# A change to a kernel

A Trainium2 kernel in raw Bass. Each change is traced through the code before it is run; then its result is given, and at the end why.

## The inputs

From the reference program:

~~~python
kernel_name = 'mk_conv_seq_d2_conv_nchw384_r2_936206'
~~~

The reference program's inputs, by name, type and shape:

~~~text
x: float32 [32, 192, 32, 32]
L0_conv_qkv_w: float32 [192, 576]
L0_conv_qkv_b: float32 [576]
L0_conv_proj_w: float32 [192, 192]
L0_conv_proj_b: float32 [192]
L0_conv_rel_bias: float32 [225, 12]
L0_conv_norm1_g: float32 [192]
L0_conv_norm1_b: float32 [192]
L0_conv_norm2_g: float32 [192]
L0_conv_norm2_b: float32 [192]
L0_conv_fc1_w: float32 [192, 768]
L0_conv_fc1_b: float32 [768]
L0_conv_fc2_w: float32 [768, 192]
L0_conv_fc2_b: float32 [192]
L1_conv_gamma1: float32 [192]
L1_conv_beta1: float32 [192]
L1_conv_w_qkv: float32 [192, 576]
L1_conv_b_qkv: float32 [576]
L1_conv_w_proj: float32 [192, 192]
L1_conv_b_proj: float32 [192]
L1_conv_gamma2: float32 [192]
L1_conv_beta2: float32 [192]
L1_conv_w_fc1: float32 [192, 768]
L1_conv_b_fc1: float32 [768]
L1_conv_w_fc2: float32 [768, 192]
L1_conv_b_fc2: float32 [192]
~~~

## The kernel

This version passes the check below. Parts that the changes do not touch are left out, as marked.

~~~python
from contextlib import ExitStack
import concourse.bass as bass
from concourse import mybir
F32 = mybir.dt.float32
F16 = mybir.dt.float16
BF16 = mybir.dt.bfloat16
ALU = mybir.AluOpType
ACT = mybir.ActivationFunctionType
AX = mybir.AxisListType
IMAGES, C, SIDE = 32, 192, 32
HEADS, HD = 12, 16
PAIRS = HEADS // 2
WS, SHIFT = 8, 4
WIN = WS * WS
TOK = 2 * WIN
TILES = SIDE * SIDE // TOK
LAYERS = 2
STEPS = LAYERS * TILES
GROUP = 4
PHASES = STEPS // GROUP
HID = 4 * C
HC = HID // 128
CB = 64
WSCALE = 64.0
UNSCALE = 1.0 / WSCALE
QSCALE = HD ** -0.5
VW = HD + 1
CREDIT = 4
FIRST, LAST = 4, 4 + STEPS
EPS = 1e-5
KINDS = 4
REGIONS = 4
def visit(n):
    layer, group = ((1, 1), (0, 1), (1, 0), (0, 0))[n // GROUP % PHASES]
    return layer, group * GROUP + n % GROUP
def visit_in_layer(n):
    layer, _ = visit(n)
    return (n + (0 if layer else GROUP)) // (2 * GROUP) * GROUP + n % GROUP
def mlp_phase(s):
    return (s - FIRST) // GROUP - 1, (s - FIRST) % GROUP
def window_pieces(t):
    i, jp = t // 2, t % 2
    rows = [(0, WS, WS * i + SHIFT)] if i < 3 else [(0, SHIFT, SIDE - SHIFT), (SHIFT, SHIFT, 0)]
    cols = [(0, 2, 0, WS, SHIFT)] if jp == 0 else [
        (0, 1, 0, WS, 2 * WS + SHIFT), (1, 1, 0, SHIFT, SIDE - SHIFT), (1, 1, SHIFT, SHIFT, 0)]
    return [(w0, nw, r0, nr, c0, nc, row, col) for r0, nr, row in rows for w0, nw, c0, nc, col in cols]
def box_pairs(t, tile_view, image_view):
    tv = tile_view.rearrange("p k (w r c) -> p k w r c", w=2, r=WS)
    iv = image_view.rearrange("p k (r c) -> p k r c", r=SIDE)
    out = []
    for w0, nw, r0, nr, c0, nc, row, col in window_pieces(t):
        if nw == 2:
            for k in range(2):
                out.append((tv[:, k, :, r0:r0 + nr, :],
                            iv[:, k, row:row + nr, col:col + 2 * WS].rearrange("p r (w c) -> p w r c", w=2)))
        else:
            out.append((tv[:, :, w0, r0:r0 + nr, c0:c0 + nc], iv[:, :, row:row + nr, col:col + nc]))
    return out
def swin_program(nc, x, layers, rel_bias, ident_in, q_mask_in, k_mask_in, out):
    H2 = C // 2
    with ExitStack() as ctx:
        def sb(name, shape, dt):
            return ctx.enter_context(nc.sbuf_tensor(name, shape, dt))
        def sem(name):
            return ctx.enter_context(nc.semaphore(name))
        banks = [ctx.enter_context(nc.psum_tensor(f"bank{i}", [128, 512], F32)) for i in range(4)]
        ps_s = ctx.enter_context(nc.psum_tensor("ps_s", [128, 2, 512], F32))
        ps_t = ctx.enter_context(nc.psum_tensor("ps_t", [128, 2, 512], F32))
        ps_tr, ps_o, ps_qk, ps_v = banks
        ps_t16 = [ps_t[:, i, :].bitcast(F16) for i in range(2)]
        ident = sb("ident", [128, 128], F32)
        ident16 = sb("ident16", [128, 128], F16)
        pair_ident = sb("pair_ident", [128, 128], F16)
# ... lines 74 to 86 left out
        w_qkv = [sb(f"w_qkv{l}", [128, 5, 3 * C], F16) for l in range(LAYERS)]
# ... lines 88 to 91 left out
        b_qk = [sb(f"b_qk{l}", [128, 2 * C], F16) for l in range(LAYERS)]
# ... lines 93 to 108 left out
        spare = sb("spare", [1, 1], F32)
        xn = sb("xn", [128, 2, 2, C], F32)
        xs = sb("xs", [128, 2, 2, 2, C], F16)
        xt = sb("xt", [128, 2, 3, TOK], F16)
        ht = sb("ht", [128, 2, 3, GROUP * TOK], F16)
        qk = sb("qk", [128, 2, 2 * HEADS, 4, HD], F16)
        qt = sb("qt", [128, 2, PAIRS, TOK], F16)
        kt = sb("kt", [128, 2, PAIRS, TOK], F16)
        v_blk = sb("v_blk", [128, 2, 2, PAIRS, 2, 2, VW], F16)
        smax = sb("smax", [128, 2, 2, PAIRS], BF16)
        p_tok = sb("p_tok", [128, 2, PAIRS, 2, WIN], F32)
# ... lines 120 to 133 left out
        tables = sem("tables")
        pool_chain = sem("pool_chain")
        COUNT = {name: STEPS for name in (
            "bn1a bn1 ln1a ln1b ln1 bias1 hi1 lo1 qk_mm v_mm mask_set qk_hi qk_lo v_hi v_lo tqk q_evac "
            "k_evac s_mm max_done shift exp_done tp p_hi p_lo pv o_evac inv_done o_norm o_hi o_lo "
            "pr resid1 bn2a bn2 ln2a ln2b ln2 bias2 hi2 lo2 fc2 resid2").split()}
        AHEAD = dict.fromkeys(COUNT, GROUP)
        COUNT |= {name: PHASES * HC for name in ("fc1", "gelu", "h_hi", "h_lo")}
        AHEAD |= {name: HC for name in ("fc1", "gelu", "h_hi", "h_lo")}
        COUNT |= {name: TILES for name in ("xtr", "x_in", "otr", "y_ready")}
        AHEAD |= {name: 0 for name in ("xtr", "x_in", "otr", "y_ready")}
        COUNT["exp_loaded"], AHEAD["exp_loaded"] = PHASES, 1
        S = {name: sem(name) for name in COUNT}
        LANDED = {name: [sem(f"{name}_even"), sem(f"{name}_odd")] for name in ("xt_in", "ht_in", "ot_in")}
        x_loaded = sem("x_loaded")
        x_ordered = sem("x_ordered")
        y_stored = sem("y_stored")
        def when(eng, it, name, n):
            eng.wait_ge(S[name], it * COUNT[name] + (n + 1 + AHEAD[name] + CREDIT))
        def landed(eng, it, name, n):
            eng.wait_ge(LANDED[name][n % 2], it * (8 * STEPS) + 16 * ((n + GROUP) // 2 + 1 + CREDIT))
        def stream(n, which):
            layer, t = visit(n)
            return x_tok[:, t, :] if layer else (x_new, x_mid)[which][:, t % GROUP, :]
        def run(eng, slot):
            for s in range(-2 * GROUP, FIRST):
                slot(0, s, lambda n: n >= -GROUP)
            with eng.Fori(0, IMAGES) as it:
                for s in range(FIRST, LAST):
                    slot(it, s, lambda n: True)
            for s in range(LAST, STEPS + GROUP + 8):
                slot(IMAGES - 1, s, lambda n: n < STEPS + GROUP)
        def v_places(n, par, w, part):
            src = ps_v[w * WIN:(w + 1) * WIN, 0:C].rearrange("p (g a d) -> p g a d", a=2, d=HD)[:, :, par]
            return src, v_blk[par * 64:par * 64 + 64, n % 2, part, :, par, w, 0:HD]
        block = ctx.enter_context(nc.Block())
        A, B = slice(0, 128), slice(128, C)
        @block.sync
        def _(sp):
# ... lines 173 to 176 left out
            def column(v, a, n):
                return v[a:a + n].rearrange("(c a) -> c a", a=1)
            def norm_columns(l, i, v):
                for dst, src in ((cols[:, l, i, 0:1], column(v, 0, 128)), (cols[0:CB, l, i, 1:2], column(v, 128, CB)),
                                 (cols[CB:128, l, i, 1:2], column(v, 0, CB)), (cols[:, l, i, 2:3], column(v, CB, 128))):
                    sp.dma_start(dst, src).then_inc(norm_in[l], 16)
            def weight_rows(j, v, n):
                for dst, src in ((stage[:, j % 2, 0, 0:n], v[0:128, :]), (stage[0:CB, j % 2, 1, 0:n], v[128:C, :]),
                                 (stage[CB:128, j % 2, 1, 0:n], v[0:CB, :]), (stage[:, j % 2, 2, 0:n], v[CB:C, :])):
                    sp.dma_start(dst, src).then_inc(w_in[j], 16)
# ... lines 187 to 221 left out
            def load(image):
                sp.dma_start(x_img[:, :, :], x[image].rearrange("(k p) h w -> p k (h w)", k=2)).then_inc(x_loaded, 16)
            def store(image):
                sp.dma_start(out[image].rearrange("(k p) h w -> p k (h w)", k=2), y_img[:, :, :])\
                    .then_inc(y_stored, 16)
            sp.wait_ge(x_ordered, 2)
            load(1)
            def slot(it, s, live):
                def ge(name, n):
                    when(sp, it, name, n)
                def norm1_turn(n):
                    ge("lo1", n)
                    ge("v_mm", n - 2)
                    sp.dma_start_transpose(xt[:, n % 2], xs[:, 0, n % 2].rearrange("p a c -> p (a c)"))\
                        .then_inc(LANDED["xt_in"][n % 2], 16)
                def norm2_turn(n):
                    ge("lo2", n)
                    if n >= 0:
                        ge("fc1", (n // GROUP - 2) * HC + HC - 1)
                    tok = slice((n % GROUP) * TOK, (n % GROUP + 1) * TOK)
                    sp.dma_start_transpose(ht[:, n // GROUP % 2, :, tok], xs[:, 1, n % 2].rearrange("p a c -> p (a c)"))\
                        .then_inc(LANDED["ht_in"][n % 2], 16)
                def o_turn(n):
                    ge("o_lo", n)
                    ge("pr", n - 2)
                    sp.dma_start_transpose(ot[:, n % 2], os[:, n % 2].rearrange("p a c -> p (a c)"))\
                        .then_inc(LANDED["ot_in"][n % 2], 16)
                if live(s - 4):
                    norm2_turn(s - 4)
                if live(s + 2):
                    norm1_turn(s + 2)
                if live(s - 2):
                    o_turn(s - 2)
                if s == 12:
                    ge("y_ready", GROUP - 1)
                    store(sp.snap((it + IMAGES - 1) % IMAGES))
                if s == 14:
                    sp.wait_ge(x_ordered, 2 * it + 4)
                    load(sp.snap((it + 2) % IMAGES))
            run(sp, slot)
            when(sp, IMAGES - 1, "y_ready", TILES + GROUP - 1)
            store(IMAGES - 1)
            sp.wait_ge(y_stored, 16 * (IMAGES + 1))
            sp.wait_ge(x_loaded, 16 * (IMAGES + 2))
        W_DMAS = [9, 4, 5, 1]
        @block.tensor
        def _(pe):
            mm = nc.tensor.matmul
            for name in ("qk_mm", "v_mm", "tqk", "s_mm", "shift", "tp", "pv", "pr", "fc1", "fc2",
                         "xtr", "otr"):
                pe.sem_inc(S[name], CREDIT)
            for l in range(LAYERS):
                sA1, sB1 = cols[:, l, 1, 0:1], cols[0:CB, l, 1, 1:2]
                sA2, sB2 = cols[:, l, 3, 0:1], cols[0:CB, l, 3, 1:2]
                pe.wait_ge(norm_in[l], 16 * 16)
                pe.wait_ge(w_in[4 * l], 16 * W_DMAS[0])
                pe.wait_ge(made, 1 + 4 * l)
                mm(ps_qk[0:1, 0:2 * C], sA1, stage[:, 0, 0, 0:2 * C], start=True, stop=False)
                mm(ps_qk[0:1, 0:2 * C], sB1, stage[0:CB, 0, 1, 0:2 * C], start=False, stop=True)
# ... lines 281 to 299 left out
            def slot(it, s, live):
                def ge(name, n):
                    when(pe, it, name, n)
                def take_tr(reader, n):
                    ge(*tr_reader)
                    tr_reader[:] = [reader, n]
                def contract(dst, w, blocks, n0, n1, bias=None):
                    for i, (blk, part) in enumerate(((0, 0), (0, 3), (2, 2), (1, 1), (1, 4))):
                        last = mm(dst, blocks[:, blk, :], w[:, part, n0:n1], start=(i == 0), stop=(i == 4 and bias is None))
                    if bias is not None:
                        last = mm(dst, bias_rows[:, :], bias[:, :], start=False, stop=True)
                    return last
                def x_transpose(n):
                    layer, t = visit(n)
                    take_tr("x_in", visit_in_layer(n))
                    if s == FIRST + GROUP:
                        ge("y_ready", -1)
                    if t % GROUP == 0:
                        pe.wait_ge(x_ordered, 2 * (it + (n + GROUP) // STEPS) + t // GROUP + 1)
                    for k in range(2):
                        last = nc.tensor.transpose(ps_tr[:, k * H2:(k + 1) * H2], x_win[:, k, t * TOK:(t + 1) * TOK],
                                                   ident[0:H2, 0:H2])
                    last.then_inc(S["xtr"], 1)
                def qk_product(n):
                    layer, t = visit(n)
                    ge("resid1", n - 4)
                    landed(pe, it, "xt_in", n)
                    contract(ps_qk[:, 0:2 * C], w_qkv[layer], xt[:, n % 2], 0, 2 * C, b_qk[layer])\
                        .then_inc(S["qk_mm"], 1)
                def v_product(n):
                    layer, t = visit(n)
                    if in_v is not None:
                        ge("resid2", in_v)
                    else:
                        ge("v_lo", n - 1)
                    contract(ps_v[:, 0:C], w_qkv[layer], xt[:, n % 2], 2 * C, 3 * C)\
                        .then_inc(S["v_mm"], 1)
                def qk_transpose(n):
                    ge("p_lo", n - 2)
                    ge("qk_lo", n)
                    ge("mask_set", n)
                    for qk_half in range(2):
                        for g in range(PAIRS):
                            h = qk_half * HEADS + 2 * g
                            last = nc.tensor.transpose(ps_t16[qk_half][:, g * TOK:(g + 1) * TOK],
                                                       qk[:, n % 2, h:h + 2].rearrange("p h s d -> p (h s d)"),
                                                       ident16[:, :])
                    last.then_inc(S["tqk"], 1)
                def scores(n):
                    layer, t = visit(n)
                    p, place = mlp_phase(n)
                    if place == 0 and p >= -1:
                        ge("gelu", p * HC + HC - 1)
                    ge("exp_done", n - 1)
                    ge("q_evac", n)
                    ge("k_evac", n)
                    if layer == 0:
                        for par in range(2):
                            mm(ps_s[:, par, 0:PAIRS * WIN], pair_ident[:, :], bias_tab[:, par, :, :],
                               start=True, stop=False, skip_group_check=True)
                    else:
                        pe.nop(nofuse=True)
                    for g in range(PAIRS):
                        for w in range(2):
                            for par in range(2):
                                rows = slice(par * 64, par * 64 + 64)
                                tok = slice(w * WIN, (w + 1) * WIN)
                                last = mm(ps_s[w * WIN:(w + 1) * WIN, par, g * WIN:(g + 1) * WIN],
                                          qt[rows, n % 2, g, tok], kt[rows, n % 2, g, tok],
                                          start=(layer == 1 and g == 0), stop=False, skip_group_check=True)
                    last.then_inc(S["s_mm"], 1)
                def shift_scores(n):
                    ge("max_done", n)
                    for par in range(2):
                        last = mm(ps_s[:, par, 0:PAIRS * WIN].rearrange("p (g k) -> p g k", g=PAIRS), neg_ident[:, :],
                                  smax[:, n % 2, par, :].unsqueeze(2).broadcast_to([128, PAIRS, WIN]),
                                  start=False, stop=True, skip_group_check=True)
                    last.then_inc(S["shift"], 1)
                def p_transpose(n):
                    if not live(n + 1):
                        ge("p_lo", n - 1)
                    ge("exp_done", n)
                    for g in range(PAIRS):
                        last = nc.tensor.transpose(ps_t[:, g // 3, (g % 3) * TOK:(g % 3 + 1) * TOK],
                                                   p_tok[:, n % 2, g].rearrange("p a k -> p (a k)"), ident[:, :])
                    last.then_inc(S["tp"], 1)
                def pv_product(n):
                    q, at = mlp_phase(s - 1)
                    if q >= -1 and at == 1:
                        ge("resid2", q * GROUP + 1)
                    ge("o_evac", n - 1)
                    ge("v_lo", n)
                    ge("p_lo", n)
                    for g in range(PAIRS):
                        for i, (ps, vs) in enumerate(((0, 0), (0, 1), (1, 0))):
                            last = mm(ps_o[:, g * 4 * VW:(g + 1) * 4 * VW], pt[:, n % 2, ps, g, :],
                                      v_blk[:, n % 2, vs, g].rearrange("p a w d -> p (a w d)"),
                                      start=(i == 0), stop=(i == 2))
                    last.then_inc(S["pv"], 1)
                def projection(n):
                    layer, t = visit(n)
                    if live(n + 3):
                        ge("qk_lo", n + 3)
                    else:
                        ge("resid1", n - 1)
                    landed(pe, it, "ot_in", n)
                    contract(ps_qk[:, 0:C], w_proj[layer], ot[:, n % 2], 0, C)\
                        .then_inc(S["pr"], 1)
                def hidden(m):
                    layer, _ = visit(p * GROUP)
                    u = p * HC + m
                    if m == 0:
                        for n in (p * GROUP + GROUP - 2, p * GROUP + GROUP - 1):
                            landed(pe, it, "ht_in", n)
                        ge("exp_done", min(s - 1, end))
                    if m >= 2:
                        ge("gelu", u - 2)
                    for i, (part, blk) in enumerate(((0, 0), (3, 0), (2, 2), (1, 1), (4, 1))):
                        last = mm(ps_s[:, u % 2, :], w_fc1[layer][:, part, m * 128:(m + 1) * 128],
                                  ht[:, p % 2, blk, :], start=(i == 0), stop=(i == 4))
                    last.then_inc(S["fc1"], 1)
                def mlp_out(n, bank):
                    layer, t = visit(n)
                    tok = slice((t % GROUP) * TOK, (t % GROUP + 1) * TOK)
                    if n % GROUP == 0:
                        ge("h_lo", p * HC + HC - 1)
                    for m in range(HC):
                        for i, (hs, ws) in enumerate(((0, 0), (0, 1), (1, 0))):
                            last = mm(bank[:, 0:C], hid16[:, hs, m, tok], w_fc2[layer][:, ws, m, :],
                                      start=(m == 0 and i == 0), stop=(m == HC - 1 and i == 2))
                    last.then_inc(S["fc2"], 1)
                def y_transpose(n):
                    layer, t = visit(n)
                    take_tr("y_ready", visit_in_layer(n))
                    ge("resid2", n)
                    for k in range(2):
                        last = nc.tensor.transpose(ps_tr[0:H2, k * TOK:(k + 1) * TOK], x_tok[:, t, k * H2:(k + 1) * H2],
                                                   ident[:, :])
                    last.then_inc(S["otr"], 1)
# ... lines 439 to 442 left out
                in_v = p * GROUP + (0, 0, 2, 3)[place] if out_slot else None
                last_block = out_slot and visit(p * GROUP)[0] == 1
                x_due = live(s + 4) and visit(s + 4)[0] == 0
                if live(s):
                    qk_product(s)
                if hid_slot:
                    hidden(0)
                    hidden(1)
# ... lines 451 to 454 left out
                    mlp_out(in_v, ps_v)
                    if last_block and place == 2:
                        y_transpose(p * GROUP + 1)
                if live(s):
                    qk_transpose(s)
                if live(s - 2) and not hid_slot:
                    pv_product(s - 2)
                if hid_slot:
# ... lines 463 to 484 left out
        @block.scalar
        def _(act):
            copy = nc.scalar.activation
            for name in ("x_in", "qk_hi", "v_hi", "k_evac", "exp_done", "p_hi", "o_evac",
                         "hi2", "gelu", "y_ready", "exp_loaded"):
                act.sem_inc(S[name], CREDIT)
            act.wait_ge(made, 1 + 4 * LAYERS)
            def slot(it, s, live):
                def ge(name, n):
                    when(act, it, name, n)
                def x_evac(n):
                    ge("xtr", visit_in_layer(n))
                    copy(stream(n, 0), ps_tr[:, 0:C], ACT.Copy).then_inc(S["x_in"], 1)
                def norm2_hi(n):
                    ge("ln2", n)
                    landed(act, it, "ht_in", n - 2)
                    copy(xs[:, 1, n % 2, 0, :], xn[:, 1, n % 2, :], ACT.Copy).then_inc(S["hi2"], 1)
                def qk_hi(n):
                    ge("qk_mm", n)
                    for i, places in enumerate((slice(0, 2), slice(0, 3, 2))):
                        src = ps_qk[:, i * C:(i + 1) * C].rearrange("p (h d) -> p h d", d=HD).unsqueeze(2)
                        last = copy(qk[:, n % 2, i * HEADS:(i + 1) * HEADS, places, :],
                                    src.broadcast_to([128, HEADS, 2, HD]), ACT.Copy, scale=UNSCALE)
                    last.then_inc(S["qk_hi"], 1)
                def v_hi(n):
                    ge("v_mm", n)
                    for par in range(2):
                        for w in range(2):
                            src, dst = v_places(n, par, w, 0)
                            last = copy(dst, src, ACT.Copy, scale=UNSCALE)
                    last.then_inc(S["v_hi"], 1)
                def k_evac(n):
                    ge("tqk", n)
                    copy(kt[:, n % 2].rearrange("p g t -> p (g t)"), ps_t16[1][:, 0:PAIRS * TOK], ACT.Copy)\
                        .then_inc(S["k_evac"], 1)
                def exp(n):
                    ge("shift", n)
                    nc.scalar.activation(p_tok[:, n % 2].rearrange("p g a k -> p a g k"),
                                         ps_s[:, :, 0:PAIRS * WIN].rearrange("p a (g k) -> p a g k", g=PAIRS),
                                         ACT.Exp).then_inc(S["exp_done"], 1)
                def p_hi(n):
                    ge("tp", n)
                    copy(pt[:, n % 2, 0].rearrange("p (b g) t -> p b (g t)", b=2), ps_t[:, :, 0:3 * TOK], ACT.Copy)\
                        .then_inc(S["p_hi"], 1)
                def o_evac(n):
                    ge("pv", n)
                    ge("o_hi", n - 2)
                    for w in range(2):
                        rows = slice(w * WIN, (w + 1) * WIN)
                        src = ps_o[rows, 0:4 * PAIRS * VW].rearrange("p (h w d) -> p h w d", w=2, d=VW)[:, :, w]
                        last = copy(o_raw[rows, n % 2], src, ACT.Copy)
                    last.then_inc(S["o_evac"], 1)
                def gelu(m):
                    layer, _ = visit(p * GROUP)
                    u = p * HC + m
                    ge("fc1", u)
                    ge("h_lo", u - 2)
                    nc.scalar.activation(hid[:, u % 2, :], ps_s[:, u % 2, :], ACT.Gelu, bias=b_fc1[layer][:, m:m + 1],
                                         scale=UNSCALE).then_inc(S["gelu"], 1)
                def load_exp():
                    ge("exp_loaded", p - 1)
                    nc.scalar.activation(spare[:, :], half[0:1, :], ACT.Exp).then_inc(S["exp_loaded"], 1)
                def y_evac(n):
                    layer, t = visit(n)
                    ge("otr", visit_in_layer(n))
                    if t == 0:
                        act.wait_ge(y_stored, it * 16 + 16)
                    tile = ps_tr[0:H2, 0:2 * TOK].rearrange("p (k t) -> p k t", k=2)
                    for win, img in box_pairs(t, tile, y_img[:, :, :]):
                        last = copy(img, win, ACT.Copy)
                    last.then_inc(S["y_ready"], 1)
                p, place = mlp_phase(s)
                mlp = p >= -1
                hid_slot = mlp and place == 0
                last_block = mlp and place and visit(p * GROUP)[0] == 1
                x_due = live(s + 4) and visit(s + 4)[0] == 0
                if live(s):
                    qk_hi(s)
                if hid_slot:
                    gelu(0)
                if live(s - 4) and hid_slot:
                    norm2_hi(s - 4)
                if last_block and place == 2:
                    y_evac(p * GROUP + 1)
                if hid_slot:
                    gelu(1)
                if live(s):
                    k_evac(s)
                if hid_slot:
                    gelu(2)
                if live(s - 2) and not hid_slot:
# ... lines 576 to 597 left out
        @block.vector
        def _(dve):
            v = nc.vector
            for name in ("bn1a", "bn1", "qk_lo", "v_lo", "q_evac", "max_done", "p_lo", "inv_done",
                         "resid1", "bn2a", "bn2", "lo2", "h_lo", "resid2"):
                dve.sem_inc(S[name], CREDIT)
            steps = [0]
            def link(ins):
                steps[0] += 1
                ins.then_inc(dve_chain, 1)
                dve.wait_ge(dve_chain, steps[0])
# ... lines 609 to 627 left out
            def split(hi, lo, src):
                link(v.tensor_copy(hi, src))
                link(v.tensor_tensor(lo, src, hi, ALU.subtract))
# ... lines 631 to 672 left out
            def slot(it, s, live):
                def ge(name, n):
                    when(dve, it, name, n)
                def statistics(n, which):
                    a = "12"[which]
                    layer, _ = visit(n)
                    if which == 1:
                        ge("resid1", n)
                    elif layer == 0:
                        ge("x_in", visit_in_layer(n))
                    elif n >= STEPS - GROUP or s >= FIRST:
                        ge("resid2", n - 3 * GROUP)
                    v.bn_stats(bn6[:, which, n % 2, :], stream(n, which)).then_inc(S[f"bn{a}a"], 1)
                def mean_variance(n, which):
                    a = "12"[which]
                    ge(f"bn{a}a", n)
                    ge("ln" + a, n - 2)
                    dve.nop(nofuse=True)
                    v.bn_aggr(mv[:, which, n % 2, :], bn6[:, which, n % 2, :]).then_inc(S["bn" + a], 1)
                def norm_lo(n):
                    ge("hi2", n)
                    v.tensor_tensor(xs[:, 1, n % 2, 1, :], xn[:, 1, n % 2, :], xs[:, 1, n % 2, 0, :],
                                    ALU.subtract).then_inc(S["lo2"], 1)
                def qk_lo(n):
                    ge("qk_hi", n)
                    for i, place in enumerate((2, 1)):
                        heads = slice(i * HEADS, (i + 1) * HEADS)
                        last = v.scalar_tensor_tensor(
                            out=qk[:, n % 2, heads, place, :],
                            in0=ps_qk[:, i * C:(i + 1) * C].rearrange("p (h d) -> p h d", d=HD), scalar=UNSCALE,
                            in1=qk[:, n % 2, heads, 0, :], op0=ALU.mult, op1=ALU.subtract)
                    last.then_inc(S["qk_lo"], 1)
                def v_lo(n):
                    ge("v_hi", n)
                    for par in range(2):
                        for w in range(2):
                            src, dst = v_places(n, par, w, 1)
                            last = v.scalar_tensor_tensor(out=dst, in0=src, scalar=UNSCALE,
                                                          in1=v_places(n, par, w, 0)[1],
                                                          op0=ALU.mult, op1=ALU.subtract)
                    last.then_inc(S["v_lo"], 1)
                def q_evac(n):
                    ge("tqk", n)
                    v.tensor_copy(qt[:, n % 2].rearrange("p g t -> p (g t)"), ps_t16[0][:, 0:PAIRS * TOK])\
                        .then_inc(S["q_evac"], 1)
                def row_max(n):
                    ge("s_mm", n)
                    v.tensor_reduce(smax[:, n % 2], ps_s[:, :, 0:PAIRS * WIN].rearrange("p a (g k) -> p a g k", g=PAIRS),
                                    AX.X, ALU.max).then_inc(S["max_done"], 1)
                def p_lo(n):
                    ge("p_hi", n)
                    v.tensor_tensor(pt[:, n % 2, 1].rearrange("p (b g) t -> p b (g t)", b=2), ps_t[:, :, 0:3 * TOK],
                                    pt[:, n % 2, 0].rearrange("p (b g) t -> p b (g t)", b=2), ALU.subtract)\
                        .then_inc(S["p_lo"], 1)
                def inverse_sums(n):
                    ge("o_evac", n)
                    v.reciprocal(o_inv[:, n % 2, :], o_raw[:, n % 2, :, HD]).then_inc(S["inv_done"], 1)
                def residual(n, src, out, old, product, bias, done):
                    ge(product, n)
                    ge(bias, n)
                    v.scalar_tensor_tensor(out=out, in0=src, scalar=UNSCALE, in1=old,
                                           op0=ALU.mult, op1=ALU.add).then_inc(S[done], 1)
                def attention_residual(n):
                    residual(n, ps_qk[:, 0:C], stream(n, 1), stream(n, 0), "pr", "bias1", "resid1")
                def mlp_residual(n, bank):
                    residual(n, bank[:, 0:C], x_tok[:, visit(n)[1], :], stream(n, 1), "fc2", "bias2", "resid2")
                def hidden_lo(m):
                    u = p * HC + m
                    ge("gelu", u)
                    ge("h_hi", u)
                    v.tensor_tensor(hid16[:, 1, m, :], hid[:, u % 2, :], hid16[:, 0, m, :], ALU.subtract)\
                        .then_inc(S["h_lo"], 1)
                p, place = mlp_phase(s)
                mlp = p >= -1
                hid_slot = mlp and place == 0
                if live(s):
                    qk_lo(s)
                if mlp and place:
                    mlp_residual(p * GROUP + (0, 0, 2, 3)[place], ps_v)
                if live(s):
                    q_evac(s)
                if mlp and place == 1 and live(s + 2):
                    statistics(s + 2, 0)
                    mean_variance(s + 2, 0)
                if live(s - 4) and hid_slot:
                    norm_lo(s - 4)
                if hid_slot:
# ... lines 760 to 781 left out
                if mlp and place == 1:
                    mlp_residual(p * GROUP + 1, ps_o)
                norms = [(n, which) for n, which in ((s - 3, 1), (s + 3, 0))
                         if live(n) and not (hid_slot and which == 0)]
                for n, which in norms:
                    statistics(n, which)
                for n, which in norms:
# ... lines 789 to 791 left out
        def _(pool):
# ... lines 793 to 795 left out
            def order_tile(t):
                for win, img in box_pairs(t, x_win[:, :, t * TOK:(t + 1) * TOK], x_img[:, :, :]):
                    last = g_.tensor_scalar(win, img, 1.0, 0.0, ALU.mult, ALU.add)
                if t % GROUP == GROUP - 1:
                    last.then_inc(x_ordered, 1)
            ORDERED = {4: (0, 1), 5: (2, 3), 12: (4, 5, 6), 13: (7,)}
            def order_tiles(it, s):
                if ORDERED[s][0] % GROUP == 0:
                    when(pool, it, "xtr", ORDERED[s][0] + GROUP - 1)
                if s == FIRST:
                    pool.wait_ge(x_loaded, it * 16 + 32)
                pool.nop(nofuse=True)
                for t in ORDERED[s]:
                    order_tile(t)
# ... lines 810 to 813 left out
            def link(ins):
                steps[0] += 1
                ins.then_inc(pool_chain, 1)
                pool.wait_ge(pool_chain, steps[0])
# ... lines 818 to 831 left out
            last.then_inc(tables, 1)
            pool.wait_ge(made, 1 + 4 * LAYERS)
            def slot(it, s, live):
                def ge(name, n):
                    when(pool, it, name, n)
                def set_mask(n):
                    layer, t = visit(n)
                    kind = 2 * (t // 2 == 3) + t % 2 if layer == 0 else KINDS
                    ge("tqk", n - 2)
                    pool.nop(nofuse=True)
                    g_.tensor_scalar(qk[:, n % 2, HEADS:2 * HEADS, 3, 0:REGIONS],
                                     k_mask[:, kind, :].unsqueeze(1).broadcast_to([128, HEADS, REGIONS]),
                                     1.0, 0.0, ALU.mult, ALU.add).then_inc(S["mask_set"], 1)
                def scale(n, which):
                    a, r = "12"[which], n % 2
                    ge("bn" + a, n)
                    pool.nop(nofuse=True)
                    g_.tensor_scalar(nmean[:, which, r:r + 1], mv[:, which, r, 0:1], -1.0, 0.0, ALU.mult, ALU.add)
                    g_.tensor_scalar(vare[:, which, r:r + 1], mv[:, which, r, 1:2], EPS, 1.0, ALU.add, ALU.mult)\
                        .then_inc(S[f"ln{a}a"], 1)
                    ge(f"ln{a}a", n)
                    g_.tensor_tensor(rstd[:, which, r:r + 1], vare[:, which, r:r + 1], half[:, :], ALU.pow)\
                        .then_inc(S[f"ln{a}b"], 1)
                def apply(n, which):
                    a, r = "12"[which], n % 2
                    ge(f"ln{a}b", n)
                    ge("lo" + a, n - 2)
                    pool.nop(nofuse=True)
                    g_.tensor_scalar(xn[:, which, r, :], stream(n, which), nmean[:, which, r:r + 1],
                                     rstd[:, which, r:r + 1], ALU.add, ALU.mult).then_inc(S["ln" + a], 1)
                    if which == 0:
                        landed(pool, it, "xt_in", n - 2)
                        pool.nop(nofuse=True)
                        g_.tensor_scalar(xs[:, 0, r, 0, :], stream(n, 0), nmean[:, 0, r:r + 1], rstd[:, 0, r:r + 1],
                                         ALU.add, ALU.mult).then_inc(S["hi1"], 1)
                def add_bias(n, which):
                    bias = (b_proj, b_fc2)[which][visit(n)[0]]
                    g_.tensor_tensor(stream(n, which), stream(n, which), bias[:, :], ALU.add)\
                        .then_inc(S["bias" + "12"[which]], 1)
                def o_norm(n):
                    ge("inv_done", n)
                    landed(pool, it, "ot_in", n - 2)
                    for dst, done in ((o_tok[:, n % 2, :], "o_norm"), (os[:, n % 2, 0, :], "o_hi")):
                        g_.tensor_tensor(dst.rearrange("p (h d) -> p h d", d=HD), o_raw[:, n % 2, :, 0:HD],
                                         o_inv[:, n % 2, :].unsqueeze(2).broadcast_to([128, HEADS, HD]), ALU.mult)\
                            .then_inc(S[done], 1)
                def o_lo(n):
                    ge("o_hi", n)
                    g_.tensor_tensor(os[:, n % 2, 1, :], o_tok[:, n % 2, :], os[:, n % 2, 0, :], ALU.subtract)\
                        .then_inc(S["o_lo"], 1)
                def norm1_lo(n):
                    ge("hi1", n)
                    g_.tensor_tensor(xs[:, 0, n % 2, 1, :], xn[:, 0, n % 2, :], xs[:, 0, n % 2, 0, :],
                                     ALU.subtract).then_inc(S["lo1"], 1)
                def hidden_hi(m):
                    u = p * HC + m
                    ge("gelu", u)
                    pool.nop(nofuse=True)
                    g_.tensor_scalar(hid16[:, 0, m, :], hid[:, u % 2, :], 1.0, 0.0, ALU.mult, ALU.add)\
                        .then_inc(S["h_hi"], 1)
                p, place = mlp_phase(s)
                hid_slot = p >= -1 and place == 0
                if live(s + 1):
                    set_mask(s + 1)
                if live(s - 4):
                    scale(s - 4, 1)
                    apply(s - 4, 1)
                    add_bias(s - 4, 1)
                if hid_slot:
                    hidden_hi(0)
                    hidden_hi(1)
                    if live(s + 2):
                        scale(s + 2, 0)
                    hidden_hi(2)
                    hidden_hi(3)
                    if live(s + 2):
                        apply(s + 2, 0)
                    hidden_hi(4)
                    if live(s + 2):
                        add_bias(s + 2, 0)
                    hidden_hi(5)
                elif live(s + 2):
                    scale(s + 2, 0)
                    apply(s + 2, 0)
                    add_bias(s + 2, 0)
                if live(s - 2):
                    o_norm(s - 2)
                if live(s + 2):
                    norm1_lo(s + 2)
                if live(s - 2):
                    o_lo(s - 2)
                if s in ORDERED:
                    order_tiles(it, s)
            run(pool, slot)
_BLOCKS = [
# ... lines 927 to 933 left out
def _constants(np):
# ... lines 935 to 937 left out
    q_mask[np.arange(TOK), np.tile(2 * (r >= SHIFT) + (c >= SHIFT), 2)] = 1.0
# ... lines 939 to 949 left out
def kernel(**inputs):
# ... lines 951 to 958 left out
    for name, a in given.items():
        a = _np.ascontiguousarray(a)
        arrays[f"in_{name}_dram"] = a
        args[name] = nc.dram_tensor(f"in_{name}_dram", a.shape, _mybir.dt.from_np(a.dtype), kind="ExternalInput").ap()
    out = nc.dram_tensor("out_0_dram", (IMAGES, C, SIDE, SIDE), _mybir.dt.float32, kind="ExternalOutput").ap()
# ... lines 964 to 969 left out
~~~

## The check

Each version is built for the chip and then run in the instruction-level simulator with its race detector on. The run must end, and the outputs must be finite and agree with the reference within bounds. A version can fail by a data race, a semaphore race, a deadlock, NaN or inf, wrong values, a read of memory that it has not written, or a refusal by the build. The simulator fills memory that was never written with NaN and refuses most reads of bytes that still belong to an earlier tile. The race detector takes semaphore waits and drains, with what follows from them, as order. Queue order serves between TensorE's matmuls and transposes, except in the row-tile case below; on another engine it does not order a compute instruction's write after an earlier compute instruction's read, whatever the distance. It also counts as data races, when nothing orders them, two engines on one PSUM bank and 32-partition quadrant, reads included; two matmuls from different row tiles of one tiling mode into one bank and quadrant; and two Pool instructions in which different Q7 cores both read or both write the same 16 partitions, the cores being counted from each operand's start partition. A wait on an engine's compute instruction covers its earlier compute instructions. Most reads of SBUF or PSUM bytes last written under another tensor's name are refused, padding included.

## Change 1, to the kernel above

~~~diff
--- before.py
+++ after.py
@@ -67,7 +67,6 @@
         ps_s = ctx.enter_context(nc.psum_tensor("ps_s", [128, 2, 512], F32))
         ps_t = ctx.enter_context(nc.psum_tensor("ps_t", [128, 2, 512], F32))
         ps_tr, ps_o, ps_qk, ps_v = banks
-        ps_t16 = [ps_t[:, i, :].bitcast(F16) for i in range(2)]
         ident = sb("ident", [128, 128], F32)
         ident16 = sb("ident16", [128, 128], F16)
         pair_ident = sb("pair_ident", [128, 128], F16)
@@ -109,11 +108,10 @@
         spare = sb("spare", [1, 1], F32)
         xn = sb("xn", [128, 2, 2, C], F32)
         xs = sb("xs", [128, 2, 2, 2, C], F16)
-        xt = sb("xt", [128, 2, 3, TOK], F16)
+        xt = sb("xt", [128, 3, 3, TOK], F16)
         ht = sb("ht", [128, 2, 3, GROUP * TOK], F16)
         qk = sb("qk", [128, 2, 2 * HEADS, 4, HD], F16)
-        qt = sb("qt", [128, 2, PAIRS, TOK], F16)
-        kt = sb("kt", [128, 2, PAIRS, TOK], F16)
+        qkt = sb("qkt", [128, 2, 2 * PAIRS, TOK], F16)
         v_blk = sb("v_blk", [128, 2, 2, PAIRS, 2, 2, VW], F16)
         smax = sb("smax", [128, 2, 2, PAIRS], BF16)
         p_tok = sb("p_tok", [128, 2, PAIRS, 2, WIN], F32)
@@ -134,8 +132,8 @@
         tables = sem("tables")
         pool_chain = sem("pool_chain")
         COUNT = {name: STEPS for name in (
-            "bn1a bn1 ln1a ln1b ln1 bias1 hi1 lo1 qk_mm v_mm mask_set qk_hi qk_lo v_hi v_lo tqk q_evac "
-            "k_evac s_mm max_done shift exp_done tp p_hi p_lo pv o_evac inv_done o_norm o_hi o_lo "
+            "bn1a bn1 ln1a ln1b ln1 bias1 hi1 lo1 qk_mm v_mm mask_set qk_hi qk_lo v_hi v_lo "
+            "s_mm max_done shift exp_done tp p_hi p_lo pv o_evac inv_done o_norm o_hi o_lo "
             "pr resid1 bn2a bn2 ln2a ln2b ln2 bias2 hi2 lo2 fc2 resid2").split()}
         AHEAD = dict.fromkeys(COUNT, GROUP)
         COUNT |= {name: PHASES * HC for name in ("fc1", "gelu", "h_hi", "h_lo")}
@@ -144,7 +142,7 @@
         AHEAD |= {name: 0 for name in ("xtr", "x_in", "otr", "y_ready")}
         COUNT["exp_loaded"], AHEAD["exp_loaded"] = PHASES, 1
         S = {name: sem(name) for name in COUNT}
-        LANDED = {name: [sem(f"{name}_even"), sem(f"{name}_odd")] for name in ("xt_in", "ht_in", "ot_in")}
+        LANDED = {name: [sem(f"{name}_even"), sem(f"{name}_odd")] for name in ("xt_in", "ht_in", "ot_in", "qkt_in")}
         x_loaded = sem("x_loaded")
         x_ordered = sem("x_ordered")
         y_stored = sem("y_stored")
@@ -231,8 +229,8 @@
                     when(sp, it, name, n)
                 def norm1_turn(n):
                     ge("lo1", n)
-                    ge("v_mm", n - 2)
-                    sp.dma_start_transpose(xt[:, n % 2], xs[:, 0, n % 2].rearrange("p a c -> p (a c)"))\
+                    ge("v_mm", n - 3)
+                    sp.dma_start_transpose(xt[:, n % 3], xs[:, 0, n % 2].rearrange("p a c -> p (a c)"))\
                         .then_inc(LANDED["xt_in"][n % 2], 16)
                 def norm2_turn(n):
                     ge("lo2", n)
@@ -246,10 +244,18 @@
                     ge("pr", n - 2)
                     sp.dma_start_transpose(ot[:, n % 2], os[:, n % 2].rearrange("p a c -> p (a c)"))\
                         .then_inc(LANDED["ot_in"][n % 2], 16)
+                def qk_turn(n):
+                    ge("qk_lo", n)
+                    ge("mask_set", n)
+                    ge("s_mm", n - 2)
+                    sp.dma_start_transpose(qkt[:, n % 2], qk[:, n % 2].rearrange("p h s d -> p (h s d)"))\
+                        .then_inc(LANDED["qkt_in"][n % 2], 16)
+                if live(s + 1):
+                    qk_turn(s + 1)
+                if live(s + 2):
+                    norm1_turn(s + 2)
                 if live(s - 4):
                     norm2_turn(s - 4)
-                if live(s + 2):
-                    norm1_turn(s + 2)
                 if live(s - 2):
                     o_turn(s - 2)
                 if s == 12:
@@ -267,7 +273,7 @@
         @block.tensor
         def _(pe):
             mm = nc.tensor.matmul
-            for name in ("qk_mm", "v_mm", "tqk", "s_mm", "shift", "tp", "pv", "pr", "fc1", "fc2",
+            for name in ("qk_mm", "v_mm", "s_mm", "shift", "tp", "pv", "pr", "fc1", "fc2",
                          "xtr", "otr"):
                 pe.sem_inc(S[name], CREDIT)
             for l in range(LAYERS):
@@ -322,9 +328,9 @@
                     last.then_inc(S["xtr"], 1)
                 def qk_product(n):
                     layer, t = visit(n)
-                    ge("resid1", n - 4)
+                    ge("resid1", n - 5)
                     landed(pe, it, "xt_in", n)
-                    contract(ps_qk[:, 0:2 * C], w_qkv[layer], xt[:, n % 2], 0, 2 * C, b_qk[layer])\
+                    contract(ps_qk[:, 0:2 * C], w_qkv[layer], xt[:, n % 3], 0, 2 * C, b_qk[layer])\
                         .then_inc(S["qk_mm"], 1)
                 def v_product(n):
                     layer, t = visit(n)
@@ -332,27 +338,15 @@
                         ge("resid2", in_v)
                     else:
                         ge("v_lo", n - 1)
-                    contract(ps_v[:, 0:C], w_qkv[layer], xt[:, n % 2], 2 * C, 3 * C)\
+                    contract(ps_v[:, 0:C], w_qkv[layer], xt[:, n % 3], 2 * C, 3 * C)\
                         .then_inc(S["v_mm"], 1)
-                def qk_transpose(n):
-                    ge("p_lo", n - 2)
-                    ge("qk_lo", n)
-                    ge("mask_set", n)
-                    for qk_half in range(2):
-                        for g in range(PAIRS):
-                            h = qk_half * HEADS + 2 * g
-                            last = nc.tensor.transpose(ps_t16[qk_half][:, g * TOK:(g + 1) * TOK],
-                                                       qk[:, n % 2, h:h + 2].rearrange("p h s d -> p (h s d)"),
-                                                       ident16[:, :])
-                    last.then_inc(S["tqk"], 1)
                 def scores(n):
                     layer, t = visit(n)
                     p, place = mlp_phase(n)
                     if place == 0 and p >= -1:
                         ge("gelu", p * HC + HC - 1)
                     ge("exp_done", n - 1)
-                    ge("q_evac", n)
-                    ge("k_evac", n)
+                    landed(pe, it, "qkt_in", n)
                     if layer == 0:
                         for par in range(2):
                             mm(ps_s[:, par, 0:PAIRS * WIN], pair_ident[:, :], bias_tab[:, par, :, :],
@@ -365,7 +359,7 @@
                                 rows = slice(par * 64, par * 64 + 64)
                                 tok = slice(w * WIN, (w + 1) * WIN)
                                 last = mm(ps_s[w * WIN:(w + 1) * WIN, par, g * WIN:(g + 1) * WIN],
-                                          qt[rows, n % 2, g, tok], kt[rows, n % 2, g, tok],
+                                          qkt[rows, n % 2, g, tok], qkt[rows, n % 2, PAIRS + g, tok],
                                           start=(layer == 1 and g == 0), stop=False, skip_group_check=True)
                     last.then_inc(S["s_mm"], 1)
                 def shift_scores(n):
@@ -376,8 +370,7 @@
                                   start=False, stop=True, skip_group_check=True)
                     last.then_inc(S["shift"], 1)
                 def p_transpose(n):
-                    if not live(n + 1):
-                        ge("p_lo", n - 1)
+                    ge("p_lo", n - 1)
                     ge("exp_done", n)
                     for g in range(PAIRS):
                         last = nc.tensor.transpose(ps_t[:, g // 3, (g % 3) * TOK:(g % 3 + 1) * TOK],
@@ -398,8 +391,8 @@
                     last.then_inc(S["pv"], 1)
                 def projection(n):
                     layer, t = visit(n)
-                    if live(n + 3):
-                        ge("qk_lo", n + 3)
+                    if live(n + 4):
+                        ge("qk_lo", n + 4)
                     else:
                         ge("resid1", n - 1)
                     landed(pe, it, "ot_in", n)
@@ -443,8 +436,8 @@
                 in_v = p * GROUP + (0, 0, 2, 3)[place] if out_slot else None
                 last_block = out_slot and visit(p * GROUP)[0] == 1
                 x_due = live(s + 4) and visit(s + 4)[0] == 0
-                if live(s):
-                    qk_product(s)
+                if live(s + 1):
+                    qk_product(s + 1)
                 if hid_slot:
                     hidden(0)
                     hidden(1)
@@ -455,8 +448,6 @@
                     mlp_out(in_v, ps_v)
                     if last_block and place == 2:
                         y_transpose(p * GROUP + 1)
-                if live(s):
-                    qk_transpose(s)
                 if live(s - 2) and not hid_slot:
                     pv_product(s - 2)
                 if hid_slot:
@@ -485,7 +476,7 @@
         @block.scalar
         def _(act):
             copy = nc.scalar.activation
-            for name in ("x_in", "qk_hi", "v_hi", "k_evac", "exp_done", "p_hi", "o_evac",
+            for name in ("x_in", "qk_hi", "v_hi", "exp_done", "p_hi", "o_evac",
                          "hi2", "gelu", "y_ready", "exp_loaded"):
                 act.sem_inc(S[name], CREDIT)
             act.wait_ge(made, 1 + 4 * LAYERS)
@@ -501,6 +492,7 @@
                     copy(xs[:, 1, n % 2, 0, :], xn[:, 1, n % 2, :], ACT.Copy).then_inc(S["hi2"], 1)
                 def qk_hi(n):
                     ge("qk_mm", n)
+                    landed(act, it, "qkt_in", n - 2)
                     for i, places in enumerate((slice(0, 2), slice(0, 3, 2))):
                         src = ps_qk[:, i * C:(i + 1) * C].rearrange("p (h d) -> p h d", d=HD).unsqueeze(2)
                         last = copy(qk[:, n % 2, i * HEADS:(i + 1) * HEADS, places, :],
@@ -513,10 +505,6 @@
                             src, dst = v_places(n, par, w, 0)
                             last = copy(dst, src, ACT.Copy, scale=UNSCALE)
                     last.then_inc(S["v_hi"], 1)
-                def k_evac(n):
-                    ge("tqk", n)
-                    copy(kt[:, n % 2].rearrange("p g t -> p (g t)"), ps_t16[1][:, 0:PAIRS * TOK], ACT.Copy)\
-                        .then_inc(S["k_evac"], 1)
                 def exp(n):
                     ge("shift", n)
                     nc.scalar.activation(p_tok[:, n % 2].rearrange("p g a k -> p a g k"),
@@ -558,8 +546,8 @@
                 hid_slot = mlp and place == 0
                 last_block = mlp and place and visit(p * GROUP)[0] == 1
                 x_due = live(s + 4) and visit(s + 4)[0] == 0
-                if live(s):
-                    qk_hi(s)
+                if live(s + 1):
+                    qk_hi(s + 1)
                 if hid_slot:
                     gelu(0)
                 if live(s - 4) and hid_slot:
@@ -568,8 +556,6 @@
                     y_evac(p * GROUP + 1)
                 if hid_slot:
                     gelu(1)
-                if live(s):
-                    k_evac(s)
                 if hid_slot:
                     gelu(2)
                 if live(s - 2) and not hid_slot:
@@ -598,7 +584,7 @@
         @block.vector
         def _(dve):
             v = nc.vector
-            for name in ("bn1a", "bn1", "qk_lo", "v_lo", "q_evac", "max_done", "p_lo", "inv_done",
+            for name in ("bn1a", "bn1", "qk_lo", "v_lo", "max_done", "p_lo", "inv_done",
                          "resid1", "bn2a", "bn2", "lo2", "h_lo", "resid2"):
                 dve.sem_inc(S[name], CREDIT)
             steps = [0]
@@ -711,10 +697,6 @@
                                                           in1=v_places(n, par, w, 0)[1],
                                                           op0=ALU.mult, op1=ALU.subtract)
                     last.then_inc(S["v_lo"], 1)
-                def q_evac(n):
-                    ge("tqk", n)
-                    v.tensor_copy(qt[:, n % 2].rearrange("p g t -> p (g t)"), ps_t16[0][:, 0:PAIRS * TOK])\
-                        .then_inc(S["q_evac"], 1)
                 def row_max(n):
                     ge("s_mm", n)
                     v.tensor_reduce(smax[:, n % 2], ps_s[:, :, 0:PAIRS * WIN].rearrange("p a (g k) -> p a g k", g=PAIRS),
@@ -745,15 +727,10 @@
                 p, place = mlp_phase(s)
                 mlp = p >= -1
                 hid_slot = mlp and place == 0
-                if live(s):
-                    qk_lo(s)
+                if live(s + 1):
+                    qk_lo(s + 1)
                 if mlp and place:
                     mlp_residual(p * GROUP + (0, 0, 2, 3)[place], ps_v)
-                if live(s):
-                    q_evac(s)
-                if mlp and place == 1 and live(s + 2):
-                    statistics(s + 2, 0)
-                    mean_variance(s + 2, 0)
                 if live(s - 4) and hid_slot:
                     norm_lo(s - 4)
                 if hid_slot:
@@ -782,7 +759,7 @@
                 if mlp and place == 1:
                     mlp_residual(p * GROUP + 1, ps_o)
                 norms = [(n, which) for n, which in ((s - 3, 1), (s + 3, 0))
-                         if live(n) and not (hid_slot and which == 0)]
+                         if live(n)]
                 for n, which in norms:
                     statistics(n, which)
                 for n, which in norms:
@@ -837,7 +814,7 @@
                 def set_mask(n):
                     layer, t = visit(n)
                     kind = 2 * (t // 2 == 3) + t % 2 if layer == 0 else KINDS
-                    ge("tqk", n - 2)
+                    landed(pool, it, "qkt_in", n - 2)
                     pool.nop(nofuse=True)
                     g_.tensor_scalar(qk[:, n % 2, HEADS:2 * HEADS, 3, 0:REGIONS],
                                      k_mask[:, kind, :].unsqueeze(1).broadcast_to([128, HEADS, REGIONS]),
@@ -893,33 +870,26 @@
                 hid_slot = p >= -1 and place == 0
                 if live(s + 1):
                     set_mask(s + 1)
+                if live(s + 2):
+                    scale(s + 2, 0)
+                    apply(s + 2, 0)
+                    norm1_lo(s + 2)
+                if hid_slot:
+                    hidden_hi(0)
+                    hidden_hi(1)
                 if live(s - 4):
                     scale(s - 4, 1)
                     apply(s - 4, 1)
-                    add_bias(s - 4, 1)
-                if hid_slot:
-                    hidden_hi(0)
-                    hidden_hi(1)
-                    if live(s + 2):
-                        scale(s + 2, 0)
-                    hidden_hi(2)
-                    hidden_hi(3)
-                    if live(s + 2):
-                        apply(s + 2, 0)
-                    hidden_hi(4)
-                    if live(s + 2):
-                        add_bias(s + 2, 0)
-                    hidden_hi(5)
-                elif live(s + 2):
-                    scale(s + 2, 0)
-                    apply(s + 2, 0)
+                if hid_slot:
+                    for m in range(2, HC):
+                        hidden_hi(m)
+                if live(s + 2):
                     add_bias(s + 2, 0)
                 if live(s - 2):
                     o_norm(s - 2)
-                if live(s + 2):
-                    norm1_lo(s + 2)
-                if live(s - 2):
                     o_lo(s - 2)
+                if live(s - 4):
+                    add_bias(s - 4, 1)
                 if s in ORDERED:
                     order_tiles(it, s)
             run(pool, slot)
~~~

### Trace

1. Hunks in diff order.
   - `ps_t16` is removed. `xt` goes from 2 to 3 slots. `qt` and `kt` are replaced by `qkt` [128, 2, 12, 128] F16.
   - Semaphores `tqk`, `q_evac` and `k_evac` are removed, and the pair `qkt_in` is added to `LANDED`.
   - SP: `norm1_turn` uses `xt[:, n % 3]` with `v_mm` at n-3. A new `qk_turn(s + 1)` transposes `qk` into `qkt`. The order becomes qk, norm1, norm2, o.
   - PE: `qk_product` runs for s+1, `resid1` moves to n-5, `qk_transpose` is gone, `scores` reads `qkt`, `p_transpose` always waits `p_lo(n-1)`, and `projection` waits `qk_lo(n+4)`.
   - ACT: `qk_hi(s+1)` waits `qkt_in(n-2)`; `k_evac` is gone.
   - DVE: `qk_lo(s+1)`; `q_evac` is gone; `statistics(s+3, 0)` is no longer deferred in hid slots.
   - Pool: `set_mask` waits `qkt_in(n-2)`. The slot body is reordered: norm1 work, `hidden_hi(0)`, `hidden_hi(1)`, then `scale/apply(s-4, 1)`, then the remaining `hidden_hi`.

2. Shape of the new transpose. `qk[:, n % 2]` flattens to 24·4·16 = 1536 columns, which is 12 blocks of 128, and the destination is 12 × 128. Block g holds query heads 2g and 2g+1; block `PAIRS + g` holds the key heads. `scores` reads exactly those blocks. The dtype is 2-byte, the destination is SBUF and the issuer is SP, as the Trainium skill's DMA page requires of a transpose. All transposes stay on the SP stream, so its two-stream hazard does not arise.

3. Who writes `qk` before `qk_turn(n)`? `qk_hi` writes places 0,1 (q) and 0,2 (k); `qk_lo` writes place 2 (q) and 1 (k); the mask fills the first four columns of place 3 for k. `qk_turn` waits `qk_lo(n)`, which follows `qk_hi(n)`, and `mask_set(n)`. The constant part of place 3 is in left-out lines, as it was for the removed PE transpose. For reuse, `qk_hi(n)` and `set_mask(n)` wait for landing n-2, and `qk_lo(n)` follows `qk_hi(n)`. The reader side of `qkt` is closed by `ge("s_mm", n - 2)`.

4. Can two DMAs be in flight on one `xt_in` parity, now that SP waits only `v_mm(n-3)`? `norm1_turn(n)` waits `lo1(n)`, which follows `hi1(n)`, and `apply(n, 0)` executes `landed(pool, it, "xt_in", n - 2)` before that. Landing n-2 is therefore complete. `qkt_in` is closed by `s_mm(n-2)`, which follows PE's own landed wait.

5. `ps_qk` sharing. In slot s, PE writes `qk_product(s+1)` after `resid1(s-4)`. If `projection(s-3)` closes the slot (its call is left out; `n+4` fits s+1), it waits `qk_lo(s+1)`. The bank's readers are then done in both directions.

6. Does `xt[:, n % 3]` survive the loop edge? One `Fori` trip has 16 slots, s = 4..19, and 16 mod 3 = 1. In trip 0, s = 18 writes n=20 to slot 2 and s = 19 writes n=21 to slot 0. In trip 1, s = 4 calls `qk_product(5)`, which should consume what was written as n=21 in slot 0, but it reads 5 % 3 = 2, tile 20's data. `v_product(4)` reads slot 1, which holds n=19's data. That gives finite wrong attention inputs, from the second trip on. It is a fault, but only after a whole first trip.

7. Does the moved `statistics(s+3, 0)` in a hid slot wait on something later? For layer 1 it waits `resid2(n-12)` = `resid2(s-9)`. With place 0, p·4 = s-8, so s-9 is the last tile of the previous MLP phase, handled in slot s-1. For layer 0 it waits `x_in` of s+3, transposed for `s + 4` one slot earlier. No cycle there.

8. Now the Pool reorder in a hid slot. Pool's sequence is:
   - `hidden_hi(0)`, `hidden_hi(1)`
   - then `scale(s - 4, 1)`, `apply(s - 4, 1)`, the last of which increments `ln2`.

   `hidden_hi(m)` starts with `ge("gelu", u)`. ACT's printed sequence is `gelu(0)`, then `if live(s - 4) and hid_slot: norm2_hi(s - 4)`, then a possible `y_evac`, then `gelu(1)`. `norm2_hi(n)` starts with `ge("ln2", n)`. The question is whether ACT can reach `gelu(1)` before Pool reaches `apply(s - 4, 1)`.

9. Numbers for the first hid slot, s = 4, it = 0.
   - `mlp_phase(4)` is (-1, 0), so `hid_slot` is true on both engines. `live` is always true in the loop, so n = 0.
   - Pool, `hidden_hi(1)`: u = -6 + 1 = -5, and the wait is for gelu ≥ -5 + 1 + 6 + 4 = 6. ACT supplies 4 credits, and `gelu(0)` makes 5. The sixth increment is `gelu(1)`.
   - ACT, `norm2_hi(0)`: waits ln2 ≥ 0 + 1 + 4 + 4 = 9. The credit for `ln2` is in a left-out Pool line; by the formula it is 4, and prologue applies n = -4..-1 add 4, making 8. The ninth is `apply(0, 1)`.
   - Pool stands at `hidden_hi(1)` before `apply(0, 1)`; ACT stands at `norm2_hi(0)` before `gelu(1)`.

   Each engine issues its own stream in order and a wait stops the stream behind it. The Trainium skill's PSUM page calls the ScalarE and GpSimdE queues strict FIFO. No other printed line increments `gelu` or `ln2`.

10. Could the old order have had the same cycle? Previously `scale(s - 4, 1)` and `apply(s - 4, 1)` stood before `hidden_hi(0)`, so `ln2(0)` depended only on `bn2(0)` and earlier results. The cycle is new. Prologue slots cannot meet it: for s = 3, `(3 - 4) // 4 - 1` = -2, so there is no hid slot before s = 4.

11. Remaining Pool and SP moves. `norm1_lo(s+2)` directly after `apply(s+2, 0)` waits `hi1`, already issued. `norm1_turn` before `norm2_turn` needs `lo1(s+2)`, produced ahead of `hidden_hi` on Pool. These do not break the cycle. DVE's `norm_lo(0)` waits `hi2` and stalls too, and SP's `norm2_turn(0)` waits `lo2`.

12. Weighing. The Pool–ACT cycle at s = 4 of the first trip holds on every schedule and precedes the `n % 3` slot error, which needs trip 1. Nothing traced in the prologue fails by a race, with the left-out calls reserved. The forecast is a hang: Pool waiting for `gelu(1)`, ACT waiting for `ln2(0)`.

Verdict before the run: it deadlocks (chance of passing: 2 in 100).

### Result

The version deadlocked.

~~~text
DeadlockException: Deadlock detected!
simulate(): machine quiescent with 16 timeline(s) still parked — deadlock:
  Core 0: ACT waits for PL, PL waits for ACT.
  The program has branches, so an instruction said to be still to come may never run.
  Core 0: ACT is stuck at I-3753 (RegisterAlu, just before kernel.py:492): ln2 (Sem152) is 8 and must be >= 9. PL I-6164 (TensorScalarPtr, kernel.py:837) would add 1, but comes 9 instructions after I-6149, where PL is stuck; 19 more instructions would add to it.
  Core 0: PL is stuck at I-6149 (EventSemaphore, just before kernel.py:867): gelu (Sem159) is 5 and must be >= 6. ACT I-3748 (Activation, kernel.py:530) adds 1 on each pass of its loop, and ACT is stuck in that loop at I-3753; 35 more instructions would add to it.
  Core 0: SP is stuck at I-7030 (FusedRegOps, just before kernel.py:240): lo2 (Sem155)
~~~

## Trying a fix

Steps 8 and 9 found it: PL at I-6149 is `hidden_hi(1)`, `gelu` 5 of 6; ACT at I-3753 is `norm2_hi(0)`, `ln2` 8 of 9. `apply(s - 4, 1)` must precede `hidden_hi(1)`. Step 6's `n % 3` also needs a slot count dividing 16.

~~~diff
--- before.py
+++ after.py
@@ -109,5 +109,5 @@
         xn = sb("xn", [128, 2, 2, C], F32)
         xs = sb("xs", [128, 2, 2, 2, C], F16)
-        xt = sb("xt", [128, 3, 3, TOK], F16)
+        xt = sb("xt", [128, 4, 3, TOK], F16)
         ht = sb("ht", [128, 2, 3, GROUP * TOK], F16)
         qk = sb("qk", [128, 2, 2 * HEADS, 4, HD], F16)
@@ -231,5 +231,5 @@
                     ge("lo1", n)
                     ge("v_mm", n - 3)
-                    sp.dma_start_transpose(xt[:, n % 3], xs[:, 0, n % 2].rearrange("p a c -> p (a c)"))\
+                    sp.dma_start_transpose(xt[:, n % 4], xs[:, 0, n % 2].rearrange("p a c -> p (a c)"))\
                         .then_inc(LANDED["xt_in"][n % 2], 16)
                 def norm2_turn(n):
@@ -331,5 +331,5 @@
                     ge("resid1", n - 5)
                     landed(pe, it, "xt_in", n)
-                    contract(ps_qk[:, 0:2 * C], w_qkv[layer], xt[:, n % 3], 0, 2 * C, b_qk[layer])\
+                    contract(ps_qk[:, 0:2 * C], w_qkv[layer], xt[:, n % 4], 0, 2 * C, b_qk[layer])\
                         .then_inc(S["qk_mm"], 1)
                 def v_product(n):
@@ -339,5 +339,5 @@
                     else:
                         ge("v_lo", n - 1)
-                    contract(ps_v[:, 0:C], w_qkv[layer], xt[:, n % 3], 2 * C, 3 * C)\
+                    contract(ps_v[:, 0:C], w_qkv[layer], xt[:, n % 4], 2 * C, 3 * C)\
                         .then_inc(S["v_mm"], 1)
                 def scores(n):
@@ -877,10 +877,9 @@
                 if hid_slot:
                     hidden_hi(0)
-                    hidden_hi(1)
                 if live(s - 4):
                     scale(s - 4, 1)
                     apply(s - 4, 1)
                 if hid_slot:
-                    for m in range(2, HC):
+                    for m in range(1, HC):
                         hidden_hi(m)
                 if live(s + 2):
~~~

Pool now needs only `gelu(0)` before `ln2(s - 4)`, and ACT issues `gelu(0)` before `norm2_hi`, so the cycle opens. Four `xt` slots divide the 16 slots of a trip, and `v_mm(n-3)` is stricter than reuse after four tiles needs. The price is 768 bytes more per partition against an unprinted total. The main risk is a race or cycle in left-out calls that the early hang hid. Chance of passing: 77 in 100.

The patched version passed the check.

The run confirms that the wait cycle is gone and, at this check, that the four-slot `xt` gives right values; the patched version was not run on a chip. No run tested either hunk alone. The patch cures both faults. It gives up one early `hidden_hi(1)` and 768 bytes per partition. "`apply(s - 4, 1)` must precede `hidden_hi(1)`" holds only for the printed ACT order: moving `norm2_hi` behind `gelu(1)` would be another place.

## Why change 1 failed

An in-order stream cannot pass its own wait. That comes from the code and the message; the skill's strict FIFO for ScalarE and GpSimdE queues agrees, so a chip would hang too (not run). Before the change, `apply(s - 4, 1)` stood ahead of `hidden_hi(0)`, so `ln2` owed nothing to the `gelu` of its own slot.

The second fault has its own rule, also from the code: a static `n % k` index carries a tile across the `Fori` edge only if k divides the tiles of a trip. Two `xt` slots did, and four do.

The trace in hindsight. Steps 8 and 9 decided the result.

Step 8 is false in "then a possible `y_evac`": a hid slot has place 0, while the call needs `place == 2`, so none stands there. The cycle is unaffected.

Step 9's `ln2` credit rested on a left-out line; the value in the message supports it. Step 5 rested on an unprinted `projection` call, and step 7 on an unprinted `x_transpose` call.

Step 6's `n % 3` fault recounts correctly, but the failing run stopped before it and the patched version no longer has it, so no run showed it. On the race questions in steps 3 to 5, the patched version keeps those waits and passed with the race detector on.

To carry over. When work is reordered within one engine's slot, place its waits and increments beside the partner engine's order, and check that no wait moves ahead of an increment the partner needs before it can satisfy that wait. When the slot count of a buffer changes, and its static index must find a tile that an earlier loop trip wrote, check that the count divides the tiles of one trip.
